# A change to a kernel

A Trainium2 kernel in raw Bass. Each change is traced through the code before it is run; then its result is given, and at the end why.

## The inputs

From the reference program:

~~~python
kernel_name = 'mk_recurrent_d1_jaxref_r8_22ec8c'
~~~

The reference program's inputs, by name, type and shape:

~~~text
L0_attn_x: float32 [4, 1024, 128]
L0_attn_Wqkv: float32 [384, 128]
L0_attn_Wout: float32 [128, 128]
L0_ffn_wqkv: float32 [2, 128, 1536]
L0_ffn_q_scale: float32 [2, 64]
L0_ffn_k_scale: float32 [2, 64]
L0_ffn_wo: float32 [2, 512, 128]
L0_ffn_ln_g: float32 [2, 128]
L0_ffn_ln_b: float32 [2, 128]
L0_ffn_w1: float32 [2, 128, 682]
L0_ffn_b1: float32 [2, 682]
L0_ffn_w2: float32 [2, 341, 128]
L0_ffn_b2: float32 [2, 128]
~~~

## The kernel

This version passes the check below. Parts that the changes do not touch are left out, as marked.

~~~python
from contextlib import ExitStack
import numpy as np
import concourse.bass as bass
from concourse import mybir
from concourse.alu_op_type import AluOpType as ALU
ACT = mybir.ActivationFunctionType
AX_X = mybir.AxisListType.X
F32 = mybir.dt.float32
F32R = mybir.dt.float32r
BF16 = mybir.dt.bfloat16
I32 = mybir.dt.int32
P = 128
BATCH, SEQ, DIM = 4, 1024, 128
TOKENS = BATCH * SEQ
TILES = TOKENS // P
TPB = SEQ // P
CHUNK = 512
CHUNKS = TOKENS // CHUNK
CPB = SEQ // CHUNK
ROW = SEQ + 1
DEPTH = 2
HEADS, HD, WIN = 8, 64, 64
INNER = HEADS * HD
HID = int(DIM * 4 * 2 / 3)
PARTS = [(c, min(P, HID - c)) for c in range(0, HID, P)]
NPART = len(PARTS)
AH, AHD, ABLK = 16, 8, 32
GROUPS, INGRP = 4, 4
BLKS = P // ABLK
VW = AHD + 1
NEG = -1e30
EPS = 1e-5
MAGIC = float(0x5F3759DF)
def live(n, k, count):
    return not isinstance(n, int) or 0 <= n + k < count
def wait(eng, sem, value):
    if not isinstance(value, int) or value > 0:
        eng.wait_ge(sem, value)
def steps(eng, first, start, stop, last, step):
    for n in range(first, start):
        step(n, n % 2)
    with eng.Fori(0, (stop - start) // 2) as it:
        for u in range(2):
            step(it * 2 + (start + u), (start + u) % 2)
    for n in range(stop, last + 1):
        step(n, n % 2)
def pairs(eng, count, body):
    body(0)
    with eng.Fori(1, count) as it:
        body(it)
def build(nc, a, out):
    with ExitStack() as ctx:
        def sb(name, shape, dt=F32):
            return ctx.enter_context(nc.sbuf_tensor(name, shape, dt))
        def sem(name):
            return ctx.enter_context(nc.semaphore(name))
        X = sb("X", [P, TOKENS])
        XS = [sb(f"XS{i}", [P, BATCH * ROW]) for i in range(2)]
        D = sb("D", [P, TOKENS])
        A_OUT = sb("A_OUT", [P, TOKENS])
# ... lines 61 to 72 left out
        raw = sb("raw", [P, 3 * INNER])
        wqkv = sb("wqkv", [P, 2, 3 * INNER], F32R)
# ... lines 75 to 78 left out
        raw1 = sb("raw1", [P, 2 * HID])
        w1 = sb("w1", [P, 2, 2 * HID], F32R)
        w2 = sb("w2", [P, NPART, DIM])
        vecs = sb("vecs", [P, 3])
        b1 = sb("b1", [P, 2 * NPART])
        bias1 = sb("bias1", [P, 2 * NPART])
# ... lines 85 to 98 left out
        V = sb("V", [P, 2, INNER])
        VB = sb("VB", [P, 2, INNER])
# ... lines 101 to 122 left out
        ps = ctx.enter_context(nc.psum_tensor("ps", [P, 8, CHUNK], F32))
# ... lines 124 to 127 left out
        ffn_in = sem("ffn_in")
# ... lines 129 to 136 left out
        wqkv_hi = sem("wqkv_hi")
        wqkv_made = sem("wqkv_made")
        w1_hi = sem("w1_hi")
        w1_made = sem("w1_made")
        bias_mm = sem("bias_mm")
# ... lines 142 to 145 left out
        ln_rstd = sem("ln_rstd")
# ... lines 147 to 149 left out
        xs_dma = sem("xs_dma")
# ... lines 151 to 157 left out
        x_new = sem("x_new")
# ... lines 159 to 187 left out
        l_kn = sem("l_kn")
# ... lines 189 to 192 left out
        l_tr = sem("l_tr")
# ... lines 194 to 213 left out
        def x_before_local(L):
            return CHUNKS + L * (TILES + CHUNKS)
        def x_before_ffn(L):
            return x_before_local(L) + TILES
        N_CONST = 9
        N_FFN = 3 + NPART
        NEWTON = 12
        def rstd_before(L, j):
            return NEWTON * (1 + L * CHUNKS + j)
        def xs_before_local(L):
            return 32 * (CHUNKS + L * (TILES + CHUNKS))
        def xs_before_ffn(L):
            return xs_before_local(L) + 32 * TILES
        SPLITS_BEFORE_L = [L * TILES for L in range(DEPTH)]
        def shifted(xs, j, width):
            per = SEQ // width
            return xs[:, bass.ds((j // per) * ROW + (j % per) * width, width)]
        def part(t, j, width):
            return t[:, bass.ds(j * width, width)]
        def hd(ap):
            return ap.rearrange("p (h d) -> p h d", h=HEADS)
        @block.sync
        def _(sp):
# ... lines 237 to 243 left out
            def load_attn(L):
                sp.dma_start(raw[:], a["wqkv"][L]).then_inc(attn_in, 16)
                sp.dma_start(scales[:], a["scales"][L]).then_inc(attn_in, 16)
            def load_wo(L):
                sp.dma_start(wo[:], a["wo"][L].rearrange("(c p) n -> p c n", p=P)).then_inc(wo_in, 16)
            def load_ffn(L):
                sp.dma_start(raw1[:], a["w1"][L]).then_inc(ffn_in, 16)
                for c, (u, n) in enumerate(PARTS):
                    sp.dma_start(w2[0:n, c, :], a["w2"][L, u:u + n, :]).then_inc(ffn_in, 16)
                sp.dma_start(vecs[:], a["vecs"][L]).then_inc(ffn_in, 16)
                sp.dma_start(b1[:], a["b1"][L]).then_inc(ffn_in, 16)
            def held(value):
                return value if isinstance(value, int) else sp.snap(value)
            def copy_shifted(xs, j, width, done):
                per = SEQ // width
                col, src, done = held((j // per) * ROW + (j % per) * width), held(j * width), held(done)
                late = held(col + 1)
                sp.wait_ge(x_new, done)
                sp.dma_start(xs[0:64, bass.ds(col, width)], X[0:64, bass.ds(src, width)]).then_inc(xs_dma, 16)
                sp.dma_start(xs[64:P, bass.ds(late, width)], X[64:P, bass.ds(src, width)]).then_inc(xs_dma, 16)
            load_wo(0)
            load_ffn(0)
# ... lines 266 to 269 left out
            for L in range(DEPTH):
                if L + 1 < DEPTH:
                    sp.wait_ge(wqkv_made, 1 + L)
                    load_attn(L + 1)
                def back(n, par):
                    nxt = 1 - par
                    base = L * TILES
                    turned, done = held(2 * (base + n + 1)), held(base + n + 1)
                    scored, pv1 = held(2 * (base + n)), held(base + n)
                    if live(n, 0, TILES):
                        sp.wait_ge(l_tre, turned)
                        wait(sp, l_score, scored)
                        sp.dma_start(kT[:, nxt, :, 0:WIN], kT[:, par, :, P:P + WIN]).then_inc(k_prev[nxt], 16)
                        sp.wait_ge(l_ve, done)
                        sp.dma_start(VB[64:P, par, :], V[0:64, par, :]).then_inc(v_prev[par], 16)
                        wait(sp, l_o, pv1)
                        sp.dma_start(VB[0:64, nxt, :], V[64:P, par, :]).then_inc(v_prev[nxt], 16)
                    if live(n, -2, TILES):
                        copy_shifted(XS[1], n - 2, P, x_before_local(L) + n - 1)
                if L == 0:
                    sp.wait_ge(zeros_made, 2)
                    sp.wait_ge(windows_zero, 1)
                    sp.dma_start(kT[:, 0, :, 0:WIN], kT[:, 1, :, P:P + WIN]).then_inc(k_prev[0], 16)
                    sp.dma_start(VB[0:64, 0, :], V[64:P, 1, :]).then_inc(v_prev[0], 16)
                steps(sp, 0, 2, TILES, TILES + 1, back)
                sp.wait_ge(x_new, x_before_ffn(L))
                if L + 1 < DEPTH:
                    load_wo(L + 1)
                    with sp.Fori(0, CHUNKS) as j:
                        copy_shifted(XS[0], j, CHUNK, x_before_ffn(L) + 1 + j)
                    load_ffn(L + 1)
            for half in range(2):
                sp.dma_start(part(x_in, half, TOKENS // 2), part(a["xT"], half, TOKENS // 2)).then_inc(gate_x, 16)
            with sp.Fori(0, CHUNKS) as j:
                col, made = held(j * CHUNK), held(j + 1)
                sp.wait_ge(gate_out, made)
                sp.dma_start(out[:, bass.ds(col, CHUNK)], x_in[:, bass.ds(col, CHUNK)]).then_inc(stored, 16)
            sp.wait_ge(k_prev[0], 16 * (TILES * DEPTH // 2 + 1))
            sp.wait_ge(v_prev[0], 32 * TILES * DEPTH // 2 + 16)
            sp.wait_ge(stored, 16 * CHUNKS)
        @block.tensor
        def _(pe):
            def mm(o, l, r, start=True, stop=True):
                return nc.tensor.matmul(o, l, r, start=start, stop=stop, skip_group_check=True)
            def mm3(o, l_hi, l_lo, r_hi, r_lo):
                mm(o, l_hi, r_hi, True, False)
                mm(o, l_hi, r_lo, False, False)
                return mm(o, l_lo, r_hi, False, True)
            def turn(o, i):
                return nc.tensor.matmul(o, i, ident[:], is_transpose=True, start=True, stop=True,
                                        skip_group_check=True)
            def norm_stats(r, src):
                base = r * CHUNKS
                def step(j, par):
                    if live(j, 0, CHUNKS):
                        wait(pe, ln_centred, (base + j - 1) if not isinstance(j, int) or j > 1 else 0)
                        mm(ps[:, par, :], mean_w[:], src(j)).then_inc(ln_mean, 1)
                    if live(j, -1, CHUNKS):
                        pe.wait_ge(ln_squared, base + j)
                        for k in range(4):
                            last = mm(ps[:, 2, bass.ds((j - 1) * 4 + k, 1)], sq[:, 1 - par, k * P:(k + 1) * P], mean_c[:])
                        last.then_inc(ln_var, 1)
                steps(pe, 0, 2, CHUNKS, CHUNKS, step)
            def norm_bcast(n, par, base, bank):
                pe.wait_ge(ln_diag, base + n + 1)
                mm(ps[:, bank, :], ones[:], diag[:, par, :]).then_inc(ln_bcast, 1)
# ... lines 336 to 338 left out
            def a_project(j, par):
                if live(j, 0, CHUNKS):
                    pe.wait_ge(a_split, j + 1)
                    for c in range(4):
                        wait(pe, a_tab, 4 * j + c - 3)
                        mm3(ps[:, c, :], awt[:, 0, c * P:(c + 1) * P], awt[:, 1, c * P:(c + 1) * P],
                            split[:, par, 0, :], split[:, par, 1, :]).then_inc(a_qk_mm, 1)
                if live(j, 2, CHUNKS):
                    wait(pe, x_new, j + 1)
                    norm_bcast(j + 2, par, 0, 4 + par)
# ... lines 349 to 395 left out
            for L in range(DEPTH):
# ... lines 397 to 401 left out
                def project(c, hi, lo, made):
                    mm3(ps[:, c, :], hi, lo, wqkv[:, 0, c * INNER:(c + 1) * INNER],
                        wqkv[:, 1, c * INNER:(c + 1) * INNER]).then_inc(made, 1)
                def transposed(n, par, src, ready):
                    pe.wait_ge(ready, base + n + 1)
                    for c in range(4):
                        last = turn(ps[:, 3, c * P:(c + 1) * P], src[:, par, c * P:(c + 1) * P])
                    last.then_inc(l_tr, 1)
                def local(n, par):
# ... lines 411 to 434 left out
                    def turned_probs(grp):
                        if live(n, -1, TILES):
                            pe.wait_ge(l_prob, 2 * (base + n - 1) + grp + 1)
                            wait(pe, l_pTe, 2 * (base + n - 1) + grp)
                            for s in range(4):
                                last = turn(ps[:, 6, s * P:(s + 1) * P], prob[:, nxt, grp, s * P:(s + 1) * P])
                            last.then_inc(l_pT, 1)
# ... lines 442 to 454 left out
                    if live(n, -2, TILES):
                        if not live(n, 0, TILES):
                            pe.wait_ge(x_new, x_before_local(L) + n - 2)
                        pe.wait_ge(l_oe, base + n - 1)
                        if live(n, 0, TILES):
# ... lines 460 to 476 left out
                        last.then_inc(l_o, 1)
                def live_mask(n):
                    if isinstance(n, int):
                        return min(n % TPB, 1)
                    k = n % TPB
                    return ((k + TPB - 1) // TPB)
                steps(pe, -2, 2, TILES - 2, TILES + 1, local)
                pe.wait_ge(ffn_in, 16 * N_FFN * (L + 1))
                for c in range(2 * NPART):
                    u, n = PARTS[c % NPART]
                    u += (c // NPART) * HID
                    last = mm(ps[0:n, 7, c:c + 1], raw1[:, u:u + n], vecs[:, 1:2])
                last.then_inc(bias_mm, 1)
                pe.wait_ge(xs_dma, xs_before_ffn(L))
                pe.wait_ge(w1_made, 1 + L)
                fb, nb = L * CHUNKS, (1 + L) * CHUNKS
                def ffn(j, par):
                    def up(c):
                        if live(j, 0, CHUNKS):
                            u, n = PARTS[c]
                            for side, off in ((0, HID), (1, 0)):
                                if side == 0:
                                    wait(pe, ffn_gelu, NPART * (fb + j - 1) + c + 1)
                                else:
                                    wait(pe, ffn_hid, NPART * (fb + j - 1) + c + 1)
                                w = slice(off + u, off + u + n)
                                mm3(ps[0:n, 2 + 2 * c + side, :], w1[:, 0, w], w1[:, 1, w], split[:, par, 0, :],
                                    split[:, par, 1, :]).then_inc(ffn_a if side else ffn_g, 1)
                    if live(j, 3, CHUNKS):
                        wait(pe, ln_scaled, fb + j + 2)
                        if live(j, 2, CHUNKS):
                            pe.wait_ge(ln_rstd, rstd_before(L, j + 2) + 1)
                        mm(ps[:, 0, :], mean_w[:], shifted(XS[1], j + 3, CHUNK)).then_inc(ln_mean, 1)
                    if live(j, 0, CHUNKS):
                        pe.wait_ge(ffn_lo, fb + j + 1)
                    up(0)
                    up(1)
                    if live(j, 3, CHUNKS):
                        pe.wait_ge(ln_squared, nb + j + 4)
                        for k in range(4):
                            last = mm(ps[:, 0, k:k + 1], sq[:, 1 - par, k * P:(k + 1) * P], mean_c[:])
                        last.then_inc(ln_var, 1)
                    up(2)
                    if live(j, 2, CHUNKS):
                        if live(j, 3, CHUNKS):
                            pe.wait_ge(ln_rstd, rstd_before(L, j + 3) + 1)
                        norm_bcast(j + 2, par, nb, 0)
                    if live(j, -1, CHUNKS):
                        wait(pe, x_new, (x_before_ffn(L) + j - 1) if not isinstance(j, int) or j > 1 else 0)
                        for c, (u, n) in enumerate(PARTS):
                            pe.wait_ge(ffn_hid, NPART * (fb + j - 1) + c + 1)
                            last = mm(ps[:, 1, :], w2[0:n, c, :], hid[0:n, c, :], c == 0, c == NPART - 1)
                        last.then_inc(ffn_y, 1)
                steps(pe, -3, 3, CHUNKS - 3, CHUNKS, ffn)
        @block.scalar
        def _(act):
            def norm_stats(r):
                base = r * CHUNKS
                def step(j, par):
                    act.wait_ge(ln_centred, base + j + 1)
                    wait(act, ln_var, base + j - 1)
                    nc.scalar.activation(sq[:, par, :], part(D, j, CHUNK), ACT.Square).then_inc(ln_squared, 1)
                steps(act, 0, 2, CHUNKS, CHUNKS - 1, step)
            norm_stats(0)
            def a_project(j, par):
                act.wait_ge(x_new, j + 1)
                wait(act, a_qk_mm, 4 * (j - 1))
                nc.scalar.activation(split[:, par, 0, :], part(X, j, CHUNK), ACT.Copy).then_inc(a_hi, 1)
# ... lines 545 to 570 left out
            for L in range(DEPTH):
                base = L * TILES
                def local(n, par):
                    nxt = 1 - par
                    def square(c):
                        act.wait_ge(l_qk, 2 * (base + n + 2) + c + 1)
                        wait(act, l_norm, base + n + 2)
                        nc.scalar.activation(sq[:, c, :], ps[:, c, :], ACT.Square).then_inc(l_sq, 1)
                    def turned_probs(grp):
                        act.wait_ge(l_pT, 2 * (base + n - 1) + grp + 1)
                        nc.scalar.activation(pT[:, grp, :], ps[:, 6, :], ACT.Copy).then_inc(l_pTe, 1)
                    if live(n, 2, TILES):
                        square(0)
                    if live(n, 0, TILES):
                        act.wait_ge(l_tr, 2 * (base + n) + 1)
                        nc.scalar.activation(qT[:, par, :, :], ps[:, 3, :].rearrange("p (c t) -> p c t", c=4),
                                             ACT.Copy).then_inc(l_tre, 1)
                    if live(n, 0, TILES):
                        act.wait_ge(l_v, base + n + 1)
                        wait(act, l_o, base + n - 1)
                        if live(n, -1, TILES):
                            act.wait_ge(v_prev[nxt], 32 * ((base + n - 1) // 2 + 1))
                        nc.scalar.activation(V[:, par, :], ps[:, 2, :], ACT.Copy).then_inc(l_ve, 1)
                    if live(n, -1, TILES):
                        wait(act, l_o, base + n - 1)
                        turned_probs(0)
                    if live(n, 0, TILES):
                        act.wait_ge(l_tr, 2 * (base + n) + 2)
                        nc.scalar.activation(kT[:, par, :, WIN:WIN + P], ps[:, 3, :].rearrange("p (c t) -> p c t", c=4),
                                             ACT.Copy).then_inc(l_tre, 1)
                    if live(n, 2, TILES):
                        square(1)
                    if live(n, -1, TILES):
                        turned_probs(1)
                    if live(n, -2, TILES):
                        act.wait_ge(l_o, base + n - 1)
                        wait(act, l_y, base + n - 3)
                        nc.scalar.activation(oT[:, par, :], ps[:, 7, :], ACT.Copy).then_inc(l_oe, 1)
                    if live(n, 0, TILES):
                        for grp in range(2):
                            act.wait_ge(l_max, 2 * (base + n) + grp + 1)
                            for s in range(4):
                                nc.scalar.activation(prob[:, par, grp, s * P:(s + 1) * P],
                                                     ps[:, 4 + grp, s * P:(s + 1) * P], ACT.Exp,
                                                     bias=nmax[:, par, grp * 4 + s:grp * 4 + s + 1],
                                                     accum_out=rsum[:, par, grp * 4 + s:grp * 4 + s + 1]).then_inc(l_exp, 1)
                steps(act, -2, 4, TILES - 2, TILES + 1, local)
                fb, nb = L * CHUNKS, (1 + L) * CHUNKS
                def ffn(j, par):
                    if live(j, 3, CHUNKS):
                        act.wait_ge(ln_centred, nb + j + 4)
                        act.wait_ge(ln_var, nb + j + 2)
                        nc.scalar.activation(sq[:, 1 - par, :], part(D, j + 3, CHUNK), ACT.Square).then_inc(ln_squared, 1)
                    if live(j, 0, CHUNKS):
                        for c, (u, n) in enumerate(PARTS):
                            act.wait_ge(ffn_g, NPART * (fb + j) + c + 1)
                            wait(act, ffn_hid, NPART * (fb + j - 1) + c + 1)
                            nc.scalar.activation(gel[c][0:n, :], ps[0:n, 2 + 2 * c, :], ACT.Gelu,
                                                 bias=bias1[0:n, NPART + c:NPART + c + 1]).then_inc(ffn_gelu, 1)
                    if live(j, 2, CHUNKS):
                        act.wait_ge(ln_scaled, fb + j + 3)
                        wait(act, ffn_a, NPART * (fb + j + 1))
                        nc.scalar.activation(split[:, par, 0, :], tA[:], ACT.Copy).then_inc(ffn_hi, 1)
                act.wait_ge(w1_made, 1 + L)
                steps(act, -3, 1, CHUNKS - 3, CHUNKS - 1, ffn)
            def silu(j, par):
                act.wait_ge(x_new, x_before_ffn(DEPTH - 1) + j + 1)
                nc.scalar.activation(part(X, j, CHUNK), part(X, j, CHUNK), ACT.Silu).then_inc(gate_silu, 1)
            steps(act, 0, 0, CHUNKS, CHUNKS - 1, silu)
        @block.vector
        def _(dve):
            v = nc.vector
            def rsqrt(s, t, sem, uses, s_in, low=None):
                links = [0]
                def link(ins):
                    links[0] += 1
                    ins.then_inc(sem, 1)
                    dve.wait_ge(sem, uses * NEWTON + links[0])
# ... lines 649 to 660 left out
            def newt_u(s):
                return newt[:, 1, 0:s.shape[1]]
            def split_into(slot, src, width, made, value):
                hi, lo = split[:, slot, 0, 0:width], split[:, slot, 1, 0:width]
                v.tensor_copy(hi, src).then_inc(split_hi, 1)
                dve.wait_ge(split_hi, value + 1)
                v.tensor_tensor(lo, src, hi.bitcast(F32), ALU.subtract).then_inc(made, 1)
            def norm_stats(r, src):
                base = r * CHUNKS
                def step(j, par):
                    dve.wait_ge(ln_mean, base + j + 1)
                    v.tensor_tensor(part(D, j, CHUNK), src(j), ps[:, par, :], ALU.subtract).then_inc(ln_centred, 1)
                steps(dve, 0, 0, CHUNKS, CHUNKS - 1, step)
            def norm_rstd(r):
                dve.wait_ge(ln_var, (r + 1) * CHUNKS)
                rsqrt(rstd[:], newt[:, 0, :], ln_rstd, r, ps[:, 2, 0:TILES])
# ... lines 677 to 679 left out
            def clear_first(xs):
                for b in range(BATCH):
                    last = v.memset(xs[64:P, b * ROW:b * ROW + 1], 0.0)
                last.then_inc(zeros_made, 1)
# ... lines 684 to 694 left out
            def a_project(j, par):
                nxt = 1 - par
                def rotated(c, t):
                    if live(j, 0, CHUNKS):
                        dve.wait_ge(a_qk_mm, 4 * j + c + 1)
                        wait(dve, a_rot, 2 * j + (c // 2) - 1)
                        v.tensor_tensor(t[:], ps[:, c, :], arot[:, c % 2, bass.ds((j % CPB) * CHUNK, CHUNK)],
                                        ALU.mult).then_inc(a_tab, 1)
# ... lines 703 to 708 left out
                if live(j, 1, CHUNKS):
                    dve.wait_ge(a_hi, j + 2)
                    dve.wait_ge(x_new, j + 2)
                    v.tensor_tensor(split[:, nxt, 1, :], part(X, j + 1, CHUNK), split[:, nxt, 0, :].bitcast(F32),
                                    ALU.subtract).then_inc(a_split, 1)
# ... lines 714 to 716 left out
            def a_tile(n, par):
                nxt = 1 - par
                if live(n, 1, TILES):
                    dve.wait_ge(a_score, n + 2)
                    sc = ps[:, 0:4, 0:P].rearrange("p g (h k) -> p g h k", h=INGRP)
                    v.tensor_reduce(amax[:, nxt, :], sc, AX_X, ALU.max).then_inc(a_max, 1)
                    dve.wait_ge(a_max, n + 2)
                    wait(dve, a_pT, n)
# ... lines 725 to 738 left out
                    wait(dve, a_oT, n - 1)
                    v.tensor_tensor(oA[:, par, :].rearrange("p (h c) -> p h c", h=AH), o[:, :, 0:AHD],
                                    rinvA[:, par, :].unsqueeze(2).broadcast_to([P, AH, AHD]), ALU.mult).then_inc(a_on, 1)
            steps(dve, -1, 3, TILES - 1, TILES - 1, a_tile)
            dve.wait_ge(a_done, TILES)
            clear_first(XS[1])
            def attn_weights(L):
                dve.wait_ge(attn_in, 32 * (L + 1))
                v.tensor_copy(wqkv[:, 0, :], raw[:]).then_inc(wqkv_hi, 1)
                for i in range(2):
                    sc = scales[:, i, :].unsqueeze(1).broadcast_to([P, TPB, HD])
                    tab, rot = [t.rearrange("p i (n d) -> p i n d", d=HD) for t in (ltab, lrot)]
                    v.tensor_tensor(rot[:, 2 * i], tab[:, 2 * i], sc, ALU.mult)
                    for half in range(2):
                        d, o = slice(32 * half, 32 * half + 32), slice(32 - 32 * half, 64 - 32 * half)
                        last = v.tensor_tensor(rot[:, 2 * i + 1, :, d], tab[:, 2 * i + 1, :, d], sc[:, :, o], ALU.mult)
                dve.wait_ge(wqkv_hi, 1 + L)
                v.tensor_tensor(wqkv[:, 1, :], raw[:], wqkv[:, 0, :].bitcast(F32), ALU.subtract).then_inc(wqkv_made, 1)
            def ffn_weights(L):
                dve.wait_ge(ffn_in, 16 * N_FFN * (L + 1))
                v.tensor_scalar(w1[:, 0, :], raw1[:], vecs[:, 0:1], None, ALU.mult).then_inc(w1_hi, 1)
                dve.wait_ge(bias_mm, 1 + L)
                n_last = PARTS[-1][1]
                full = lambda t: t.rearrange("p (s c) -> p s c", s=2)[:, :, 0:NPART - 1]
                rest = lambda t: t.rearrange("p (s c) -> p s c", s=2)[0:n_last, :, NPART - 1:NPART]
                v.tensor_tensor(full(bias1[:]), full(ps[:, 7, 0:2 * NPART]), full(b1[:]), ALU.add)
                v.tensor_tensor(rest(bias1[:]), rest(ps[:, 7, 0:2 * NPART]), rest(b1[:]), ALU.add)
                dve.wait_ge(w1_hi, 1 + L)
                v.scalar_tensor_tensor(w1[:, 1, :], raw1[:], vecs[:, 0:1], w1[:, 0, :].bitcast(F32), ALU.mult,
                                       ALU.subtract).then_inc(w1_made, 1)
            attn_weights(0)
            for L in range(DEPTH):
                dve.wait_ge(wqkv_made, 1 + L)
                dve.wait_ge(xs_dma, xs_before_local(L))
                base = L * TILES
                def link(m, k, slot=0):
                    y, s, u = nt[:, 0, :], nt[:, 1, :], newt[:, 1, 0:2 * HEADS]
                    if k == 1:
                        dve.wait_ge(l_norm, base + m + 1)
                        ins = v.tensor_scalar(s, s, 1e-24, None, ALU.max)
                    else:
                        dve.wait_ge(l_newton, (base + m) * NEWTON + k - 1)
                    if k == 2:
                        ins = v.tensor_scalar(y.bitcast(I32), s.bitcast(I32), 1, None, ALU.logical_shift_right)
                    elif k == 3:
                        ins = v.tensor_scalar(y.bitcast(I32), y.bitcast(I32), -1.0, MAGIC, ALU.mult, ALU.add)
                    elif k == NEWTON:
                        ins = v.scalar_tensor_tensor(ss[:, slot, :], u, 1.5, y, ALU.add, ALU.mult)
                    elif k > 3 and k % 3 == 1:
                        ins = v.tensor_tensor(u, s, y, ALU.mult)
                    elif k > 3 and k % 3 == 2:
                        ins = v.scalar_tensor_tensor(u, u, -0.5, y, ALU.mult, ALU.mult)
                    elif k > 3:
                        ins = v.scalar_tensor_tensor(y, u, 1.5, y, ALU.add, ALU.mult)
                    ins.then_inc(l_newton, 1)
                def local(n, par):
                    nxt = 1 - par
                    def links(first, last):
                        if live(n, 2, TILES):
                            for k in range(first, last + 1):
                                link(n + 2, k)
                    def maxima(grp):
                        if live(n, 0, TILES):
                            dve.wait_ge(l_score, 2 * (base + n) + grp + 1)
                            v.tensor_reduce(nmax[:, par, 4 * grp:4 * grp + 4],
                                            ps[:, 4 + grp, :].rearrange("p (s k) -> p s k", s=4),
                                            AX_X, ALU.max, negate=True).then_inc(l_max, 1)
                    if live(n, 1, TILES):
                        wait(dve, l_km, base + n + 1)
                        dve.wait_ge(l_newton, (base + n + 2) * NEWTON)
                        v.tensor_tensor(hd(kn[:]), hd(ps[:, 1, :]),
                                        ss[:, nxt, 8:16].unsqueeze(2).broadcast_to([P, HEADS, HD]),
                                        ALU.mult).then_inc(l_kn, 1)
                        wait(dve, l_tr, 2 * (base + n) - 1)
                        dve.wait_ge(l_qm, base + n + 2)
                        v.tensor_tensor(qr[:, nxt, :], tA[:], tB[:], ALU.add).then_inc(l_qr, 1)
                    if live(n, -1, TILES):
                        dve.wait_ge(l_exp, 8 * (base + n))
                        v.reciprocal(rinv[:, nxt, 4:8], rsum[:, nxt, 4:8]).then_inc(l_rinv, 1)
                    if live(n, 2, TILES):
                        pos = ((n + 2) % TPB) * HD
                        dve.wait_ge(l_sq, 2 * (base + n + 2) + 1)
                        wait(dve, l_qr, base + n + 2)
                        v.tensor_tensor(hd(tA[:]), hd(ps[:, 0, :]), row8(0, pos, 0, HD), ALU.mult)
                        v.tensor_tensor(hd(tB[:])[:, :, 0:32], hd(ps[:, 0, :])[:, :, 32:64], row8(1, pos, 0, 32), ALU.mult)
                        v.tensor_tensor(hd(tB[:])[:, :, 32:64], hd(ps[:, 0, :])[:, :, 0:32], row8(1, pos, 32, 32),
                                        ALU.mult).then_inc(l_qm, 1)
                        v.tensor_reduce(nt[:, 1, 0:8], hd(sq[:, 0, :]), AX_X, ALU.add)
                        dve.wait_ge(l_sq, 2 * (base + n + 2) + 2)
                        v.tensor_reduce(nt[:, 1, 8:16], hd(sq[:, 1, :]), AX_X, ALU.add).then_inc(l_norm, 1)
                    links(1, 1)
                    maxima(0)
                    links(2, 2)
                    if live(n, 3, TILES):
                        wait(dve, l_v, base + n + 2)
                        split_into(nxt, shifted(XS[0], n + 3, P), P, l_split, SPLITS_BEFORE_L[L] + n + 3)
                    links(3, 4)
                    maxima(1)
                    links(5, 6)
                    if live(n, -2, TILES):
                        dve.wait_ge(l_y, base + n - 1)
                        x = part(X, n - 2, P)
                        v.tensor_tensor(x, x, ps[:, 3, 0:P], ALU.add).then_inc(x_new, 1)
                    links(7, 8)
                    links(9, 9)
                    if live(n, 0, TILES):
                        dve.wait_ge(l_exp, 8 * (base + n) + 4)
                        v.reciprocal(rinv[:, par, 0:4], rsum[:, par, 0:4]).then_inc(l_rinv, 1)
                    links(10, 11)
                    if live(n, 2, TILES):
                        wait(dve, l_qn, base + n + 1)
                        wait(dve, l_kn, base + n + 1)
                        link(n + 2, NEWTON, par)
                def row8(tab, pos, off, width):
                    return lrot[:, tab, bass.ds(pos + off, width)].unsqueeze(1).broadcast_to([P, HEADS, width])
                steps(dve, -3, 2, TILES - 4, TILES + 1, local)
                ffn_weights(L)
                if L + 1 < DEPTH:
                    attn_weights(L + 1)
                dve.wait_ge(w1_made, 1 + L)
                fb, nb = L * CHUNKS, (1 + L) * CHUNKS
                def ffn(j, par):
                    def hidden(c):
                        if live(j, -1, CHUNKS):
                            u, n = PARTS[c]
                            dve.wait_ge(ffn_gelu, NPART * (fb + j - 1) + c + 1)
                            dve.wait_ge(ffn_a, NPART * (fb + j - 1) + c + 1)
                            v.scalar_tensor_tensor(hid[0:n, c, :], ps[0:n, 3 + 2 * c, :], bias1[0:n, c:c + 1],
                                                   gel[c][0:n, :], ALU.add, ALU.mult).then_inc(ffn_hid, 1)
                    def links(first, last):
                        if live(j, 3, CHUNKS):
                            y, s, u = newt[:, 0, 0:4], newt[:, 0, 4:8], newt[:, 1, 0:4]
                            for k in range(first, last + 1):
                                if k == 1:
                                    dve.wait_ge(ln_var, nb + j + 4)
                                dve.wait_ge(ln_rstd, rstd_before(L, j + 3) + k - 1)
                                if k == 1:
                                    ins = v.tensor_scalar(s, ps[:, 0, 0:4], EPS, None, ALU.add)
                                elif k == 2:
                                    ins = v.tensor_scalar(y.bitcast(I32), s.bitcast(I32), 1, None, ALU.logical_shift_right)
                                elif k == 3:
                                    ins = v.tensor_scalar(y.bitcast(I32), y.bitcast(I32), -1.0, MAGIC, ALU.mult, ALU.add)
                                elif k % 3 == 1:
                                    ins = v.tensor_tensor(u, s, y, ALU.mult)
                                elif k % 3 == 2:
                                    ins = v.scalar_tensor_tensor(u, u, -0.5, y, ALU.mult, ALU.mult)
                                else:
                                    to = rstd[:, bass.ds((j + 3) * 4, 4)] if k == NEWTON else y
                                    ins = v.scalar_tensor_tensor(to, u, 1.5, y, ALU.add, ALU.mult)
                                ins.then_inc(ln_rstd, 1)
                    wait(dve, ffn_y, (fb + j - 1) if live(j, -1, CHUNKS) else 0)
                    hidden(0)
                    if live(j, 3, CHUNKS):
                        dve.wait_ge(ln_mean, nb + j + 4)
                        v.tensor_tensor(part(D, j + 3, CHUNK), shifted(XS[1], j + 3, CHUNK), ps[:, 0, :],
                                        ALU.subtract).then_inc(ln_centred, 1)
                    hidden(1)
                    hidden(2)
                    if live(j, -2, CHUNKS):
                        dve.wait_ge(ffn_y, fb + j - 1)
                        x = part(X, j - 2, CHUNK)
                        v.scalar_tensor_tensor(x, ps[:, 1, :], vecs[:, 2:3], x, ALU.add, ALU.add).then_inc(x_new, 1)
                    links(1, 6)
                    if live(j, 2, CHUNKS):
                        dve.wait_ge(ln_bcast, nb + j + 3)
                        wait(dve, ffn_hi, fb + j + 2)
                        wait(dve, ffn_lo, fb + j + 2)
                        v.tensor_tensor(tA[:], part(D, j + 2, CHUNK), ps[:, 0, :], ALU.mult).then_inc(ln_scaled, 1)
                    links(7, 9)
                    if live(j, 2, CHUNKS):
                        dve.wait_ge(ln_scaled, fb + j + 3)
                        dve.wait_ge(ffn_hi, fb + j + 3)
                        v.tensor_tensor(split[:, par, 1, :], tA[:], split[:, par, 0, :].bitcast(F32),
                                        ALU.subtract).then_inc(ffn_lo, 1)
                    links(10, 12)
                steps(dve, -3, 3, CHUNKS - 3, CHUNKS + 1, ffn)
            dve.wait_ge(gate_x, 32)
            def gate(j, par):
                if live(j, 0, CHUNKS):
                    dve.wait_ge(gate_silu, j + 1)
                    g = part(A_OUT, j, CHUNK)
                    v.tensor_tensor(g, g, part(X, j, CHUNK), ALU.mult).then_inc(gate_mul, 1)
                if live(j, -1, CHUNKS):
                    dve.wait_ge(gate_mul, j)
                    x = part(x_in, j - 1, CHUNK)
                    v.tensor_tensor(x, x, part(A_OUT, j - 1, CHUNK), ALU.add).then_inc(gate_out, 1)
            steps(dve, 0, 2, CHUNKS, CHUNKS, gate)
        @block.gpsimd
        def _(pool):
# ... lines 928 to 930 left out
            g.memset(kT[:, 1, :, P:P + WIN], 0.0).then_inc(windows_zero, 1)
            pool.wait_ge(const_in, 16 * N_CONST)
            for s in range(2):
                last = g.tensor_copy(vexp[:, s, :].rearrange("p (b h c) -> p b h c", h=INGRP, c=VW)[:, :, :, AHD],
                                     pmask[:].unsqueeze(1).broadcast_to([P, BLKS * GROUPS, INGRP]))
            last.then_inc(vones_made, 1)
            def norm_diag(j, slot, used):
                wait(pool, ln_bcast, used)
                g.tensor_tensor(diag[:, slot, :].rearrange("p (k t) -> p k t", k=4),
                                ident[:].unsqueeze(1).broadcast_to([P, 4, P]),
                                rstd[:, bass.ds(j * 4, 4)].unsqueeze(2).broadcast_to([P, 4, P]),
                                ALU.mult).then_inc(ln_diag, 1)
            pool.wait_ge(ln_rstd, NEWTON)
            def a_project(j, par):
                if live(j, 2, CHUNKS):
                    norm_diag(j + 2, par, j + 1)
                if live(j, 0, CHUNKS):
                    for i, (dst, s, t) in enumerate(((qA, tA, tB), (kR, kA, kB))):
                        pool.wait_ge(a_tab, 4 * j + 2 * i + 2)
                        g.tensor_tensor(part(dst, j, CHUNK), s[:], t[:], ALU.add).then_inc(a_rot, 1)
            steps(pool, -2, 0, CHUNKS - 2, CHUNKS - 1, a_project)
            pool.wait_ge(a_rot, 2 * CHUNKS)
            def a_tile(n, par):
                if live(n, 0, TILES):
                    wait(pool, a_score, n - 1)
                    g.tensor_tensor(kexp[:, par, :].rearrange("p (b h k) -> p b h k", b=BLKS, h=INGRP),
                                    part(kR, n, P).rearrange("p (b k) -> p b k", b=BLKS).unsqueeze(2)
                                    .broadcast_to([P, BLKS, INGRP, ABLK]),
                                    hmask[:].unsqueeze(1).unsqueeze(3).broadcast_to([P, BLKS, INGRP, ABLK]),
                                    ALU.mult).then_inc(a_kexp, 1)
            steps(pool, 0, 2, TILES, TILES - 1, a_tile)
            for L in range(DEPTH):
                base = L * TILES
                def row8(tab, pos, off, width):
                    return lrot[:, tab, bass.ds(pos + off, width)].unsqueeze(1).broadcast_to([P, HEADS, width])
                def normalise(m, slot, grp):
                    pool.wait_ge(l_rinv, 2 * (base + m) + grp + 1)
                    p4 = prob[:, slot, grp, :].rearrange("p (s k) -> p s k", s=4)
                    g.tensor_tensor(p4, p4, rinv[:, slot, 4 * grp:4 * grp + 4].unsqueeze(2).broadcast_to([P, 4, P]),
                                    ALU.mult).then_inc(l_prob, 1)
                def local(n, par):
                    nxt = 1 - par
                    if live(n, -1, TILES):
                        normalise(n - 1, nxt, 1)
                    if live(n, 1, TILES):
                        pos = ((n + 1) % TPB) * HD
                        pool.wait_ge(l_qr, base + n + 2)
                        g.tensor_tensor(hd(qr[:, nxt, :]), hd(qr[:, nxt, :]),
                                        ss[:, nxt, 0:8].unsqueeze(2).broadcast_to([P, HEADS, HD]),
                                        ALU.mult).then_inc(l_qn, 1)
                        pool.wait_ge(l_kn, base + n + 2)
                        wait(pool, l_kr, base + n + 1)
                        g.tensor_tensor(hd(kA[:]), hd(kn[:]), row8(2, pos, 0, HD), ALU.mult)
                        g.tensor_tensor(hd(kB[:])[:, :, 0:32], hd(kn[:])[:, :, 32:64], row8(3, pos, 0, 32), ALU.mult)
                        g.tensor_tensor(hd(kB[:])[:, :, 32:64], hd(kn[:])[:, :, 0:32], row8(3, pos, 32, 32),
                                        ALU.mult).then_inc(l_km, 1)
                        pool.wait_ge(l_km, base + n + 2)
                        wait(pool, l_tr, 2 * (base + n))
                        g.tensor_tensor(kr[:, nxt, :], kA[:], kB[:], ALU.add).then_inc(l_kr, 1)
                    if live(n, 0, TILES):
                        normalise(n, par, 0)
                steps(pool, -1, 2, TILES - 2, TILES, local)
                def ffn_norm(j, par):
                    pool.wait_ge(ln_rstd, rstd_before(L, j + 1))
                    norm_diag(j, par, (1 + L) * CHUNKS + j - 1)
                steps(pool, 0, 0, CHUNKS, CHUNKS - 1, ffn_norm)
def shape_constants():
    f = np.float32
    c = {}
    c["ident"] = np.eye(P, dtype=f)
    i = np.arange(P) % WIN
    k = np.arange(2 * WIN)
    ok = np.where(k[None] < WIN, k[None] >= i[:, None], k[None] - WIN <= i[:, None])
    first = ok & ~((np.arange(P)[:, None] < WIN) & (k[None] < WIN))
    local = [np.tile(np.where(m, 0, NEG), (1, 4)) for m in (first, ok)]
    i, k = np.arange(P) % ABLK, np.arange(ABLK)
    c["masks"] = np.concatenate(local + [np.tile(np.where(k[None] <= i[:, None], 0, NEG), (1, INGRP))], 1).astype(f)
    p = np.arange(P)
    c["hmask"] = (p[:, None] // AHD % INGRP == np.arange(INGRP)[None]).astype(f)
    c["pmask"] = (p[:, None] // ABLK == np.arange(INGRP)[None]).astype(f)
    inv = (f(1.0) / f(10000.0) ** (np.arange(0, AHD, 2, dtype=f) / f(AHD))).astype(f)
    t = (np.arange(SEQ, dtype=f)[None] * inv[p % (AHD // 2)][:, None]).astype(f)
    sign = np.where(p % AHD < AHD // 2, -1, 1).astype(f)[:, None]
    c["arot"] = np.stack([np.cos(t), np.sin(t) * sign], 1).astype(f)
    half = np.arange(0, HD, 2, dtype=f)
    inv = (f(1.0) / f(10000.0) ** (half / f(HD))).astype(f)
    t = np.arange(SEQ, dtype=f)
    fr = (t[:, None] * inv[None]).astype(f)
    b = ((half + f(0.4 * HD)) / f(1.4 * HD)).astype(f)
    power = ((t - SEQ // 2) / f(WIN // 2)).astype(f)
    sc = (b[None] ** power[:, None]).astype(f)
    two = lambda x: np.concatenate([x, x], -1)
    cos, sin, sc = two(np.cos(fr)), np.concatenate([-np.sin(fr), np.sin(fr)], -1), two(sc)
    tabs = np.stack([cos * sc * 8, sin * sc * 8, cos / sc, sin / sc]).astype(f)
    c["ltab"] = np.ascontiguousarray(tabs.reshape(4, TPB, P, HD).transpose(2, 0, 1, 3).reshape(P, 4, TPB * HD))
    return c
def kernel(L0_attn_x, L0_attn_Wqkv, L0_attn_Wout, L0_ffn_wqkv, L0_ffn_q_scale, L0_ffn_k_scale, L0_ffn_wo,
# ... lines 1028 to 1050 left out
    ins = {n: nc.dram_tensor(f"in_{n}", x.shape, mybir.dt.from_np(x.dtype), kind="ExternalInput").ap()
           for n, x in arrays.items()}
    out = nc.dram_tensor("out_T", (DIM, TOKENS), F32, kind="ExternalOutput").ap()
# ... lines 1054 to 1057 left out
~~~

## The check

Each version is built for the chip and then run in the instruction-level simulator with its race detector on. The run must end, and the outputs must be finite and agree with the reference within bounds. A version can fail by a data race, a semaphore race, a deadlock, NaN or inf, wrong values, a read of memory that it has not written, or a refusal by the build. The simulator fills memory that was never written with NaN and refuses most reads of bytes that still belong to an earlier tile.

## Change 1, to the kernel above

~~~diff
--- before.py
+++ after.py
@@ -17,6 +17,7 @@
 CHUNK = 512
 CHUNKS = TOKENS // CHUNK
 CPB = SEQ // CHUNK
+TPC = CHUNK // P
 ROW = SEQ + 1
 DEPTH = 2
 HEADS, HD, WIN = 8, 64, 64
@@ -48,6 +49,12 @@
     body(0)
     with eng.Fori(1, count) as it:
         body(it)
+def handover(local, ffn, end=(None,) * 3):
+    for k in range(3):
+        if end[k]:
+            end[k]()
+        ffn(k - 3, (k - 3) % 2)
+        local(TILES - 1 + k, (TILES - 1 + k) % 2)
 def build(nc, a, out):
     with ExitStack() as ctx:
         def sb(name, shape, dt=F32):
@@ -276,6 +283,9 @@
                     base = L * TILES
                     turned, done = held(2 * (base + n + 1)), held(base + n + 1)
                     scored, pv1 = held(2 * (base + n)), held(base + n)
+                    copied = held(xs_before_local(L) + 32 * (n - 2))
+                    if live(n, -3, TILES):
+                        sp.wait_ge(xs_dma, copied)
                     if live(n, 0, TILES):
                         sp.wait_ge(l_tre, turned)
                         wait(sp, l_score, scored)
@@ -291,7 +301,7 @@
                     sp.wait_ge(windows_zero, 1)
                     sp.dma_start(kT[:, 0, :, 0:WIN], kT[:, 1, :, P:P + WIN]).then_inc(k_prev[0], 16)
                     sp.dma_start(VB[0:64, 0, :], V[64:P, 1, :]).then_inc(v_prev[0], 16)
-                steps(sp, 0, 2, TILES, TILES + 1, back)
+                steps(sp, 0, 4, TILES, TILES + 1, back)
                 sp.wait_ge(x_new, x_before_ffn(L))
                 if L + 1 < DEPTH:
                     load_wo(L + 1)
@@ -480,16 +490,16 @@
                         return min(n % TPB, 1)
                     k = n % TPB
                     return ((k + TPB - 1) // TPB)
-                steps(pe, -2, 2, TILES - 2, TILES + 1, local)
-                pe.wait_ge(ffn_in, 16 * N_FFN * (L + 1))
-                for c in range(2 * NPART):
-                    u, n = PARTS[c % NPART]
-                    u += (c // NPART) * HID
-                    last = mm(ps[0:n, 7, c:c + 1], raw1[:, u:u + n], vecs[:, 1:2])
-                last.then_inc(bias_mm, 1)
-                pe.wait_ge(xs_dma, xs_before_ffn(L))
-                pe.wait_ge(w1_made, 1 + L)
+                steps(pe, -2, 2, TILES - 2, TILES - 2, local)
                 fb, nb = L * CHUNKS, (1 + L) * CHUNKS
+                def bias():
+                    pe.wait_ge(ffn_in, 16 * N_FFN * (L + 1))
+                    pe.wait_ge(l_kn, base + TILES)
+                    for c in range(2 * NPART):
+                        u, n = PARTS[c % NPART]
+                        u += (c // NPART) * HID
+                        last = mm(ps[0:n, 1, c:c + 1], raw1[:, u:u + n], vecs[:, 1:2])
+                    last.then_inc(bias_mm, 1)
                 def ffn(j, par):
                     def up(c):
                         if live(j, 0, CHUNKS):
@@ -503,11 +513,13 @@
                                 mm3(ps[0:n, 2 + 2 * c + side, :], w1[:, 0, w], w1[:, 1, w], split[:, par, 0, :],
                                     split[:, par, 1, :]).then_inc(ffn_a if side else ffn_g, 1)
                     if live(j, 3, CHUNKS):
+                        pe.wait_ge(xs_dma, xs_before_local(L) + 32 * TPC * (j + 4))
                         wait(pe, ln_scaled, fb + j + 2)
                         if live(j, 2, CHUNKS):
                             pe.wait_ge(ln_rstd, rstd_before(L, j + 2) + 1)
                         mm(ps[:, 0, :], mean_w[:], shifted(XS[1], j + 3, CHUNK)).then_inc(ln_mean, 1)
                     if live(j, 0, CHUNKS):
+                        pe.wait_ge(w1_made, 1 + L)
                         pe.wait_ge(ffn_lo, fb + j + 1)
                     up(0)
                     up(1)
@@ -527,7 +539,9 @@
                             pe.wait_ge(ffn_hid, NPART * (fb + j - 1) + c + 1)
                             last = mm(ps[:, 1, :], w2[0:n, c, :], hid[0:n, c, :], c == 0, c == NPART - 1)
                         last.then_inc(ffn_y, 1)
-                steps(pe, -3, 3, CHUNKS - 3, CHUNKS, ffn)
+                handover(local, ffn, (bias, None, None))
+                pe.wait_ge(x_new, x_before_ffn(L))
+                steps(pe, 0, 3, CHUNKS - 3, CHUNKS, ffn)
         @block.scalar
         def _(act):
             def norm_stats(r):
@@ -614,7 +628,7 @@
                                                      ps[:, 4 + grp, s * P:(s + 1) * P], ACT.Exp,
                                                      bias=nmax[:, par, grp * 4 + s:grp * 4 + s + 1],
                                                      accum_out=rsum[:, par, grp * 4 + s:grp * 4 + s + 1]).then_inc(l_exp, 1)
-                steps(act, -2, 4, TILES - 2, TILES + 1, local)
+                steps(act, -2, 4, TILES - 2, TILES - 2, local)
                 fb, nb = L * CHUNKS, (1 + L) * CHUNKS
                 def ffn(j, par):
                     if live(j, 3, CHUNKS):
@@ -631,8 +645,9 @@
                         act.wait_ge(ln_scaled, fb + j + 3)
                         wait(act, ffn_a, NPART * (fb + j + 1))
                         nc.scalar.activation(split[:, par, 0, :], tA[:], ACT.Copy).then_inc(ffn_hi, 1)
+                handover(local, ffn)
                 act.wait_ge(w1_made, 1 + L)
-                steps(act, -3, 1, CHUNKS - 3, CHUNKS - 1, ffn)
+                steps(act, 0, 1, CHUNKS - 3, CHUNKS - 1, ffn)
             def silu(j, par):
                 act.wait_ge(x_new, x_before_ffn(DEPTH - 1) + j + 1)
                 nc.scalar.activation(part(X, j, CHUNK), part(X, j, CHUNK), ACT.Silu).then_inc(gate_silu, 1)
@@ -742,16 +757,17 @@
             steps(dve, -1, 3, TILES - 1, TILES - 1, a_tile)
             dve.wait_ge(a_done, TILES)
             clear_first(XS[1])
-            def attn_weights(L):
+            def attn_tables(L):
                 dve.wait_ge(attn_in, 32 * (L + 1))
-                v.tensor_copy(wqkv[:, 0, :], raw[:]).then_inc(wqkv_hi, 1)
                 for i in range(2):
                     sc = scales[:, i, :].unsqueeze(1).broadcast_to([P, TPB, HD])
                     tab, rot = [t.rearrange("p i (n d) -> p i n d", d=HD) for t in (ltab, lrot)]
                     v.tensor_tensor(rot[:, 2 * i], tab[:, 2 * i], sc, ALU.mult)
                     for half in range(2):
                         d, o = slice(32 * half, 32 * half + 32), slice(32 - 32 * half, 64 - 32 * half)
-                        last = v.tensor_tensor(rot[:, 2 * i + 1, :, d], tab[:, 2 * i + 1, :, d], sc[:, :, o], ALU.mult)
+                        v.tensor_tensor(rot[:, 2 * i + 1, :, d], tab[:, 2 * i + 1, :, d], sc[:, :, o], ALU.mult)
+            def attn_weights(L):
+                v.tensor_copy(wqkv[:, 0, :], raw[:]).then_inc(wqkv_hi, 1)
                 dve.wait_ge(wqkv_hi, 1 + L)
                 v.tensor_tensor(wqkv[:, 1, :], raw[:], wqkv[:, 0, :].bitcast(F32), ALU.subtract).then_inc(wqkv_made, 1)
             def ffn_weights(L):
@@ -761,11 +777,12 @@
                 n_last = PARTS[-1][1]
                 full = lambda t: t.rearrange("p (s c) -> p s c", s=2)[:, :, 0:NPART - 1]
                 rest = lambda t: t.rearrange("p (s c) -> p s c", s=2)[0:n_last, :, NPART - 1:NPART]
-                v.tensor_tensor(full(bias1[:]), full(ps[:, 7, 0:2 * NPART]), full(b1[:]), ALU.add)
-                v.tensor_tensor(rest(bias1[:]), rest(ps[:, 7, 0:2 * NPART]), rest(b1[:]), ALU.add)
+                v.tensor_tensor(full(bias1[:]), full(ps[:, 1, 0:2 * NPART]), full(b1[:]), ALU.add)
+                v.tensor_tensor(rest(bias1[:]), rest(ps[:, 1, 0:2 * NPART]), rest(b1[:]), ALU.add)
                 dve.wait_ge(w1_hi, 1 + L)
                 v.scalar_tensor_tensor(w1[:, 1, :], raw1[:], vecs[:, 0:1], w1[:, 0, :].bitcast(F32), ALU.mult,
                                        ALU.subtract).then_inc(w1_made, 1)
+            attn_tables(0)
             attn_weights(0)
             for L in range(DEPTH):
                 dve.wait_ge(wqkv_made, 1 + L)
@@ -851,11 +868,7 @@
                         link(n + 2, NEWTON, par)
                 def row8(tab, pos, off, width):
                     return lrot[:, tab, bass.ds(pos + off, width)].unsqueeze(1).broadcast_to([P, HEADS, width])
-                steps(dve, -3, 2, TILES - 4, TILES + 1, local)
-                ffn_weights(L)
-                if L + 1 < DEPTH:
-                    attn_weights(L + 1)
-                dve.wait_ge(w1_made, 1 + L)
+                steps(dve, -3, 2, TILES - 4, TILES - 2, local)
                 fb, nb = L * CHUNKS, (1 + L) * CHUNKS
                 def ffn(j, par):
                     def hidden(c):
@@ -911,7 +924,16 @@
                         v.tensor_tensor(split[:, par, 1, :], tA[:], split[:, par, 0, :].bitcast(F32),
                                         ALU.subtract).then_inc(ffn_lo, 1)
                     links(10, 12)
-                steps(dve, -3, 3, CHUNKS - 3, CHUNKS + 1, ffn)
+                handover(local, ffn, (None, None, lambda: ffn_weights(L)))
+                dve.wait_ge(w1_made, 1 + L)
+                steps(dve, 0, 3, CHUNKS - 3, CHUNKS - 3, ffn)
+                if L + 1 < DEPTH:
+                    attn_tables(L + 1)
+                ffn(CHUNKS - 2, 0)
+                if L + 1 < DEPTH:
+                    attn_weights(L + 1)
+                for j in range(CHUNKS - 1, CHUNKS + 2):
+                    ffn(j, j % 2)
             dve.wait_ge(gate_x, 32)
             def gate(j, par):
                 if live(j, 0, CHUNKS):
@@ -989,11 +1011,14 @@
                         g.tensor_tensor(kr[:, nxt, :], kA[:], kB[:], ALU.add).then_inc(l_kr, 1)
                     if live(n, 0, TILES):
                         normalise(n, par, 0)
-                steps(pool, -1, 2, TILES - 2, TILES, local)
                 def ffn_norm(j, par):
-                    pool.wait_ge(ln_rstd, rstd_before(L, j + 1))
-                    norm_diag(j, par, (1 + L) * CHUNKS + j - 1)
-                steps(pool, 0, 0, CHUNKS, CHUNKS - 1, ffn_norm)
+                    if live(j, 2, CHUNKS):
+                        pool.wait_ge(l_tr, 2 * (base + TILES))
+                        pool.wait_ge(ln_rstd, rstd_before(L, j + 3))
+                        norm_diag(j + 2, par, (1 + L) * CHUNKS + j + 1)
+                steps(pool, -1, 2, TILES - 2, TILES - 2, local)
+                handover(local, ffn_norm)
+                steps(pool, 0, 0, CHUNKS - 2, CHUNKS - 3, ffn_norm)
 def shape_constants():
     f = np.float32
     c = {}
~~~

### Trace

1. The hunks, in order.
 - `TPC = CHUNK // P` is 4. `handover` runs `ffn(-3,1)`, `local(31,1)`, `ffn(-2,0)`, `local(32,0)`, `ffn(-1,1)`, `local(33,1)`, with optional hooks.
 - SP `back`: a new wait on `xs_dma` for n >= 3; the static prefix goes from 2 to 4.
 - PE: local stops at 30. The bias matmuls move from bank 7 to bank 1 behind `l_kn`. The one wait `xs_before_ffn(L)` becomes a per-chunk `xs_dma` wait, and `w1_made` moves into `live(j,0)`. `x_new` is awaited after the handover.
 - ACT: local stops at 30, then handover, then ffn from 0.
 - DVE: `attn_weights` splits into tables and weights. Bias is read from bank 1. `ffn_weights` becomes the third hook. The tables follow `ffn(5)` and the weights follow `ffn(6)`.
 - Pool: `ffn_norm` is shifted by two chunks, with an `l_tr` wait, inside a handover.

2. Trip counts. TILES=32, CHUNKS=8, HID=341, NPART=3.
 - PE local was -2..33. It is now -2..30 plus 31, 32, 33.
 - DVE `steps(dve,-3,2,28,30)` loops 2..27, then runs 28..30.
 - DVE ffn `steps(dve,0,3,5,5)` gives 0..2, the loop 3 and 4, then 5. Next come 6 with par 0, and 7, 8, 9 by `j % 2`.
 - ACT ffn is 0, the loop 1..4, then 5..7.
 - Pool chunks are j+2 for j=-2..5, so 0..7, with slot j%2 as before.
 - SP loops 4..31, then 32 and 33.
 Nothing is skipped or doubled.

3. Bank 1. Does the bias overwrite K scores still being read? `pe.wait_ge(l_kn, base + TILES)` needs the 32nd increment, from DVE local(30), which reads `ps[:, 1, :]`. ACT's square of that bank precedes it through `l_sq` and the Newton links. The next writer is the `w2` matmul at j=1, behind `ffn_hid`. DVE raises that after `ffn_weights` in its in-order stream. The bank is clear on both sides.

4. Bank 0 at PE `ffn(-3)`. The last Q reads are DVE local(29), before the same `l_kn`. Between chunks, the mean of chunk 1 waits on `rstd_before(L,0)+1`, so the variance has been read. Broadcast of chunk 0 waits on `rstd_before(L,1)+1`, and the next mean waits on `ln_scaled`. Banks 2 to 7 are written by `up` only at j >= 0, after `pe.wait_ge(x_new, x_before_ffn(L))`. That implies tile 31's scores, probabilities, outputs and y have been consumed.

5. Do the engines block each other in the handover? PE `ffn(-3)` waits on `ln_squared`, from ACT `ffn(-3)`, which waits on `ln_centred`, from DVE `ffn(-3)`, which waits on `ln_mean` that PE has already issued. Each follows its own local(30). DVE then finishes all twelve links with `ln_var`. Local(31) exchanges among the engines as before. Pool `ffn_norm(-2)` needs `l_tr` at 2*(base+32), from PE local(31), and chunk 0's rstd from DVE `ffn(-3)`; both come earlier. PE `ffn(-2)` gets `ln_diag` from it. PE local(33) asks for `x_new` at +31, raised by DVE local(32), ahead of `ffn_weights`. No cycle shows; part of PE `local` is left out.

6. Shared SBUF. `split` slot 0 is written by ACT `ffn(-2)` after ACT local(31), which waited on `l_v` for tile 31. `sq` slot 0 is rewritten after DVE's `l_norm` reads for tile 31, through `ln_centred`. `tA` is last read by DVE local(30). `bias1` is read by ACT after `w1_made`. The allocations are partly left out, so aliases cannot be judged.

7. Split of the tables. `attn_tables(0)` precedes `attn_weights(0)`, so `wqkv_made` still comes after the reads of `scales` and `raw`, and `load_attn(1)` waits on it. For layer 1, `attn_in` is awaited in the tables before `raw` is copied. `lrot` is rewritten after all layer-0 local work. This closes.

8. `xs_dma` midway. Each tile copy is two DMAs of 16. PE at j waits for `32 * TPC * (j + 4)`: 128 at j=-3, 896 at j=3, 1024 at j=4. Can a later tile's increments fill an earlier count? SP at n=6 waits for `32*(n-2)` = 128 before issuing tile 4. In the same way it waits for 896 at n=30 before tile 28. So every threshold up to 896 is met only by the tiles meant.

9. The last threshold. At n=33 SP waits for 32*31 = 992, so tiles 0..30 have landed. It then issues tile 31's two DMAs. What must hold before the next increment of `xs_dma` can start? SP goes on to `sp.wait_ge(x_new, x_before_ffn(L))`, then `load_wo(1)`, then in layer 0 `copy_shifted(XS[0], j, CHUNK, x_before_ffn(L) + 1 + j)`. That also does `.then_inc(xs_dma, 16)`. No wait on `xs_dma` for 1024 stands between.

10. Could `x_new` carry that order indirectly? `x_before_ffn(0)+1` is raised by DVE `ffn(2)`, after `ffn_y` 1 from PE `ffn(1)` and `ln_mean` for chunk 5 from PE `ffn(2)`. PE's own strongest `xs_dma` wait behind it is 32*4*6 = 768. Tile 31's DMAs read X after its `x_new`, but nothing waits for them to land. The removed line `pe.wait_ge(xs_dma, xs_before_ffn(L))`, which stood before any ffn work, was what ordered them.

11. So at PE `ffn(4)` in layer 0 the wait for 1024 (above `xs_before_local(0)`) needs 32 more than 992. Tile 31's two DMAs and chunk 0's two into `XS[0]`, perhaps chunk 1's as well, may all be in flight. One half of tile 31 plus one half of chunk 0 meets it. The Trainium skill's DMA page ("DMA: Bandwidth & Descriptors") says two in-flight DMAs sharing a semaphore can satisfy a wait before the earlier one has landed, and that completion is not FIFO per issuing engine. Issue order on SP therefore does not help. PE would then read chunk 7 of `XS[1]` without order against tile 31's write, and DVE after it likewise. In layer 1 the `XS[0]` copies are absent and the total is unambiguous.

12. Weighing. Banks, counts and progress close on the printed lines. The fault left is the `xs_dma` wait at j=4 of layer 0, which different increments can meet. In real timing tile 31 lands long before, so values would come out right and a run without a detector would look clean; the race detector is what should object. The data race on `XS[1]` follows from the same gap and ranks behind it. The forecast is a semaphore race, with some doubt over how strictly increments on one queue are judged.

Verdict before the run: it fails with a semaphore race (chance of passing: 33 in 100).

### Result

The version failed with a semaphore race.

~~~text
SemaphoreRace: PE (I-1961) waits for semaphore $126 xs_dma >= 1280, which can be met by SP (I-270) (incremented it to 1200), SP (I-283) (incremented it to 1216), SP (I-288) (incremented it to 1232), SP (I-289) (incremented it to 1248), SP (I-292) (incremented it to 1264), SP (I-293) (incremented it to 1280) and also by SP (I-270) (incremented it to 1200), SP (I-283) (incremented it to 1216), SP (I-288) (incremented it to 1232), SP (I-289) (incremented it to 1248), SP (I-324) (incremented it to 1328), SP (I-337) (incremented it to 1344): on hardware the wait may pass after either.
~~~

## Trying a fix

Steps 9 to 11 found it. PE's 1280 is 256 + 1024 at j=4 of layer 0; 1264 and 1280 are tile 31's copies, 1328 and 1344 `XS[0]` copies. SP must see 1280 before the `XS[0]` loop; that keeps PE's per-chunk wait.

~~~diff
--- before.py
+++ after.py
@@ -304,4 +304,5 @@
                 steps(sp, 0, 4, TILES, TILES + 1, back)
                 sp.wait_ge(x_new, x_before_ffn(L))
+                sp.wait_ge(xs_dma, xs_before_ffn(L))
                 if L + 1 < DEPTH:
                     load_wo(L + 1)
~~~

Every `XS[0]` increment now follows an SP wait for 256 + 1024 = 1280, so only the tile copies can meet PE's last threshold, and tile 31 has landed before PE reads chunk 7. The new wait depends only on copies SP has already issued, so it closes no cycle. Layer 1 reaches 1536 + 1024 likewise. The remaining risk is a second fault of the handover in left-out lines or aliased buffers. Chance of passing: 82 in 100.

The patched version passed the check.

The patched version passed, so the run bears out the repair under the check; it was not run on a chip. It cures the fault and keeps the handover. `load_wo(1)` is held back needlessly, and layer 1 does not need the wait; just before the `XS[0]` loop would do. "Every `XS[0]` increment" is too wide: the wait orders layer 0's loop, not increments within the first 256.

## Why change 1 failed

The rule is in the message and on the Trainium skill's DMA page: DMAs in flight that share a semaphore can fill each other's count. Before the change, PE waited for `xs_before_ffn(L)` ahead of the ffn steps whose results release the `XS[0]` copies. In the failing version the chip guarantees no order between tile 31's landing and PE's read of chunk 7; whether tile 31 would be late after that much ffn work was not run.

The trace in hindsight. Steps 8 to 11 decided it, and they hold. Step 11's "perhaps chunk 1's as well" is borne out by the values in the message. Chunk 2 cannot join, since DVE `ffn(4)` awaits `ln_mean` from PE `ffn(4)` before its `x_new`.

Steps 5 and 6 rest partly on left-out lines: PE `local` and the allocations. The patched version keeps those parts unchanged, so under this check those doubts are settled. The second fault named, the unordered read of `XS[1]`, shares the gap, and the same wait closes it.

To carry over. When one full wait on a DMA semaphore is split into per-chunk thresholds, check for each threshold, the last above all, that the increments of every later DMA on the same semaphore, including copies to another buffer, are ordered after that wait or after the increments it counts. A wait for that count on the issuing queue before the later DMA starts gives the second order.
